# A change to a kernel

A Trainium2 kernel in Tile for eight cores. Each change is traced through the code before it is run; then its result is given, and at the end why.

## The inputs

From the reference program:

~~~python
kernel_name = 'mk_adj_preln_d1_adj_r2_febfc6'
_drawn_inputs = setup_float32
def setup_float32(seed: int=0):
    np.random.seed(seed)
    _w = jnp.asarray
    def _rec_inputs():
        import jax
        import jax.numpy as jnp
        _gk = jax.random.key(0)
        x = -0.0005207 + 1.001 * jax.random.normal(jax.random.fold_in(_gk, 1), (4096, 128), jnp.float32)
        _w = (1.0 + jnp.arange(4096, dtype=jnp.float32)) ** (-0.5)
        _w = _w / _w.mean()
        _pij = jnp.clip(0.000976562 * _w[:, None] * _w[None, :], 0.0, 1.0)
        _a = jax.random.uniform(jax.random.fold_in(_gk, 2), (4096, 4096)) < _pij
        _a = jnp.logical_or(_a, jnp.eye(4096, dtype=bool))
        _af = _a.astype(jnp.float32)
        adj = _af
        return (x, adj)
    x, adj = _rec_inputs()
    def _L0_gnn_setup():
        import jax, jax.numpy as jnp
        import numpy as np
        EPS = 1e-08
        NEG = -10000000000.0
        def _l2norm(v):
            n = jnp.sqrt(jnp.sum(v * v, axis=-1, keepdims=True))
            return v / jnp.maximum(n, EPS)
        key = jax.random.key(0)
        k1, k2, k3 = jax.random.split(key, 3)
        N, M, D = (4096, 4096, 128)
        x = jax.random.normal(k1, (N, D), dtype=jnp.float32)
        y = jax.random.normal(k2, (M, D), dtype=jnp.float32)
        adj = (jax.random.uniform(k3, (N, M)) < 0.02).astype(jnp.float32)
        adj = adj.at[jnp.arange(N), jnp.arange(N) % M].set(1.0)
        return {'x': x, 'y': y, 'adj': adj}
    _L0_gnn_all = _L0_gnn_setup()
    _L0_gnn_in = {k: v for k, v in _L0_gnn_all.items() if k in ('y',)}
    del _L0_gnn_all
    return {'x': x, 'adj': adj, 'L0_gnn_y': _L0_gnn_in['y']}
def setup_float32(seed=0):
    import zlib
    import numpy as np
    out = dict(_drawn_inputs(seed))
    spreads = {}
    factors = {}
    for name, (base, spread) in spreads.items():
        noise = np.random.default_rng([zlib.crc32(name.encode()), seed]).standard_normal(out[name].shape)
        drawn = base * np.exp(spread * noise) if base else spread * noise
        out[name] = jnp.asarray(drawn.astype(out[name].dtype))
    for name, factor in factors.items():
        out[name] = (out[name] * factor).astype(out[name].dtype)
    return out
def setup_inputs():
    return {k: jnp.asarray(v).astype(jnp.bfloat16) for k, v in setup_float32(0).items()}
~~~

## The kernel

This version passes the check below.

~~~python
from concourse import mybir
from concourse.masks import make_identity
from concourse.kernels.custom_comms.mesh import tile_mesh_allgather_device
BF = mybir.dt.bfloat16
F32 = mybir.dt.float32
ALU = mybir.AluOpType
ACTF = mybir.ActivationFunctionType
N, D, R = 4096, 128, 8
Q = N // R
J = Q // 128
T = N // 128
NY = 4
TY = T // NY
NA = 8
TA = T // NA
def input_shard_spec():
    return {
        "x": (("core_a", "core_b", "hbm"), None),
        "adj": (("core_a", "core_b", "hbm"), None),
    }
def kernel(tc, ins, outs):
    nc = tc.nc
    with (
        tc.sbuf_pool(name="const", bufs=1) as cp,
        tc.sbuf_pool(name="work", bufs=10) as wp,
        tc.psum_pool(name="ps_acc", bufs=1) as pacc,
        tc.psum_pool(name="ps_s", bufs=3) as pss,
        tc.psum_pool(name="ps_m", bufs=2) as psm,
    ):
        with tc.manual_schedule():
            body(tc, nc, ins["x"], ins["adj"], ins["L0_gnn_y"], outs[0], cp, wp, pacc, pss, psm)
def body(tc, nc, x, adj, y, out, cp, wp, pacc, pss, psm):
    x_sb = cp.tile([128, J, D], BF, name="x_sb")
    kT = [cp.tile([128, 1, TY * 128], BF, name=f"kT{c}") for c in range(NY)]
    adjT = [cp.tile([128, TA, Q], BF, name=f"adjT{c}") for c in range(NA)]
    yb = [cp.tile([128, TY, D + 1], BF, name=f"yb{c}") for c in range(NY)]
    nc.sync.dma_start(out=x_sb[:], in_=x[:, :].rearrange("(p j) d -> p j d", j=J))
    def load_y(c):
        nc.sync.dma_start_transpose(out=kT[c][:], in_=y[c * TY * 128:(c + 1) * TY * 128, :])
    def load_adj(c):
        nc.sync.dma_start_transpose(out=adjT[c][:], in_=adj[:, c * TA * 128:(c + 1) * TA * 128])
    load_y(0)
    load_y(1)
    load_adj(0)
    load_adj(1)
    load_y(2)
    load_adj(2)
    load_adj(3)
    load_y(3)
    for a in range(4, NA):
        load_adj(a)
    nc.scalar.preload_act_table_set("natural_log_exp_and_others")
    zeros = cp.tile([128, Q], BF, name="zeros")
    nc.vector.memset(zeros[:], 0.0)
    ident = cp.tile([128, 128], BF, name="ident")
    make_identity(nc, ident[:])
    ones = cp.tile([128, 1], BF, name="ones")
    nc.gpsimd.memset(ones[:], 1.0)
    mean_w = cp.tile([128, 128], F32, name="mean_w")
    nc.gpsimd.memset(mean_w[:], 0.5 / N)
    half = cp.tile([128, TY], F32, name="half")
    nc.gpsimd.memset(half[:], -0.5)
    for c in range(NY):
        nc.gpsimd.memset(yb[c][:, :, D:D + 1], 1.0)
    st = cp.tile([128, J, 6], F32, name="st")
    mv = cp.tile([128, J, 2], F32, name="mv")
    veps = cp.tile([128, J], F32, name="veps")
    vs = cp.tile([128, J], F32, name="vs")
    ss = cp.tile([128, J], F32, name="ss")
    lnq = cp.tile([128, J], F32, name="lnq")
    rq = cp.tile([128, J], F32, name="rq")
    cc = cp.tile([128, J, D], BF, name="cc")
    cs = cp.tile([128, J, D], BF, name="cs")
    qn = cp.tile([128, J, D], BF, name="qn")
    qT = cp.tile([128, 128, J], BF, name="qT")
    sq = [cp.tile([128, TY * 128], BF, name=f"sq{c}") for c in range(NY)]
    ssk = pacc.tile([128, T], F32, name="ssk")
    ssm = cp.tile([128, T], F32, name="ssm")
    lnk = cp.tile([128, TY], F32, name="lnk")
    rk = cp.tile([128, T], F32, name="rk")
    accA = pacc.tile([128, 2, D + 1], F32, name="accA")
    accB = pacc.tile([128, 2, D + 1], F32, name="accB")
    acc = [accA[:, 0], accA[:, 1], accB[:, 0], accB[:, 1]]
    yps = {}
    def warm(n):
        w = pss.tile([128, Q], F32, name="s_ps", tag="s")
        for _ in range(n):
            nc.tensor.matmul(w[:], zeros[:, 0:128], zeros[:], start=True, stop=True)
    def square(c, eng, lo=0, hi=TY):
        s = slice(lo * 128, hi * 128)
        eng.tensor_mul(sq[c][:, s], kT[c][:, 0, s], kT[c][:, 0, s])
    def key_sums(c, lo=0, hi=TY):
        for u in range(lo, hi):
            t = c * TY + u
            nc.tensor.matmul(ssk[:, t:t + 1], sq[c][:, u * 128:(u + 1) * 128], ones[:], start=True, stop=True)
        s = slice(c * TY + lo, c * TY + hi)
        nc.vector.tensor_scalar_max(ssm[:, s], ssk[:, s], 1e-16)
        return s
    def key_norms(c, lo=0, hi=TY):
        s = key_sums(c, lo, hi)
        nc.gpsimd.tensor_tensor(rk[:, s], ssm[:, s], half[:, 0:hi - lo], ALU.pow)
    def y_transpose(c, lo=0, hi=TY):
        if lo == 0:
            yps[c] = psm.tile([128, TY, 128], BF, name="yps", tag="m")
        for u in range(lo, hi):
            nc.tensor.transpose(yps[c][:, u, :], kT[c][:, 0, u * 128:(u + 1) * 128], ident[:])
    warm(8)
    for j in range(J):
        nc.vector.bn_stats(st[:, j, :], x_sb[:, j, :])
    for j in range(J):
        nc.vector.bn_aggr(mv[:, j, :], st[:, j, :])
    for j in range(J):
        nc.vector.tensor_scalar(cc[:, j, :], x_sb[:, j, :], mv[:, j, 0:1], 0.0, ALU.subtract, ALU.max)
        nc.scalar.activation(cs[:, j, :], cc[:, j, :], ACTF.Square, accum_out=ss[:, j:j + 1])
    nc.vector.tensor_scalar_add(veps[:], mv[:, :, 1], 1e-5)
    h0 = TY // 2
    square(0, nc.gpsimd, 0, h0)
    square(0, nc.vector, h0, TY)
    nc.vector.tensor_scalar_mul(vs[:], veps[:], 1e-16)
    nc.vector.tensor_max(ss[:], ss[:], vs[:])
    nc.scalar.activation(lnq[:], ss[:], ACTF.Ln, scale=65536.0)
    nc.scalar.activation(rq[:], lnq[:], ACTF.Exp, scale=-0.5)
    y_transpose(0)
    s0 = key_sums(0)
    nc.scalar.activation(lnk[:], ssm[:, s0], ACTF.Ln)
    nc.scalar.activation(rk[:, s0], lnk[:], ACTF.Exp, scale=-0.5)
    y_transpose(1)
    warm(2)
    square(1, nc.vector, 0, h0)
    qps = pss.tile([128, 2 * J, 128], BF, name="qps", tag="s")
    for j in range(J):
        if j < 3:
            nc.vector.tensor_scalar(qn[:, j, :], cc[:, j, :], rq[:, j:j + 1], 256.0, ALU.mult, ALU.mult)
        else:
            nc.scalar.activation(rq[:, j:j + 1], rq[:, j:j + 1], ACTF.Copy, scale=256.0)
            nc.scalar.activation(qn[:, j, :], cc[:, j, :], ACTF.Copy, scale=rq[:, j:j + 1])
    for j in range(J):
        nc.tensor.transpose(qps[:, j, :], qn[:, j, :], ident[:])
    qv = qT[:].rearrange("d p j -> d j p")
    nc.vector.tensor_copy(qv[:, :, 0:64], qps[:, 0:J, 0:64])
    nc.scalar.activation(qv[:, :, 64:128], qps[:, 0:J, 64:128], ACTF.Copy)
    warm(1)
    nc.vector.tensor_copy(yb[0][:, :, 0:D], yps.pop(0)[:])
    qTf = qT[:].rearrange("d p j -> d (p j)")
    es, ps_ = {}, {}
    def scores(t):
        s_ps = pss.tile([128, Q], F32, name="s_ps", tag="s")
        u = t % TY
        nc.tensor.matmul(s_ps[:], kT[t // TY][:, 0, u * 128:(u + 1) * 128], qTf, start=True, stop=True)
        e = wp.tile([128, Q], BF, name="e")
        nc.scalar.activation(e[:], s_ps[:], ACTF.Exp, scale=rk[:, t:t + 1])
        es[t] = e
    def mask(t):
        p = wp.tile([128, 128, J], BF, name="p")
        nc.vector.tensor_mul(p[:].rearrange("k p j -> k (p j)"), es.pop(t)[:], adjT[t // TA][:, t % TA, :])
        ps_[t] = p
    def pv(t, js=range(J)):
        p = ps_[t]
        for j in js:
            nc.tensor.matmul(acc[j], p[:, :, j], yb[t // TY][:, t % TY, :],
                             start=(t == 0 and j % 2 == 0), stop=(t == T - 1), skip_group_check=True)
    def y_evac(c):
        nc.vector.tensor_copy(yb[c][:, :, 0:D], yps.pop(c)[:])
    base = cp.tile([128, J, D], F32, name="base")
    rstd = cp.tile([128, J], F32, name="rstd")
    ysum = cp.tile([128, TA, D], F32, name="ysum")
    ymean = cp.tile([128, D], F32, name="ymean")
    def residual(j):
        nc.vector.scalar_tensor_tensor(base[:, j, :], cc[:, j, :], rstd[:, j:j + 1], x_sb[:, j, :], ALU.mult, ALU.add)
    def sum_y(c, i):
        v = yb[c][:, i * TA:(i + 1) * TA, 0:D]
        if c == 0 and i == 0:
            nc.gpsimd.tensor_copy(ysum[:], v)
        else:
            nc.gpsimd.tensor_add(ysum[:], ysum[:], v)
    def mean_y():
        nc.gpsimd.tensor_add(ysum[:, 0:2], ysum[:, 0:2], ysum[:, 2:4])
        nc.gpsimd.tensor_add(ysum[:, 0], ysum[:, 0], ysum[:, 1])
        ymb = psm.tile([128, D], F32, name="ymb", tag="m")
        nc.tensor.matmul(ymb[:], mean_w[:], ysum[:, 0], start=True, stop=True)
        nc.vector.tensor_copy(ymean[:], ymb[:])
    square_at = {5: 2, 16: 3}
    norms_at = {6: 2, 17: 3}
    yt_at = {7: (2, 0, 4), 8: (2, 4, 8), 18: (3, 0, 4), 19: (3, 4, 8)}
    evac_at = {2: 1, 10: 2, 21: 3}
    sum_at = {1: (0, 0), 2: (0, 1), 4: (1, 0), 7: (1, 1), 10: (2, 0), 11: (2, 1), 21: (3, 0), 22: (3, 1)}
    square(1, nc.vector, h0, TY)
    scores(0)
    scores(1)
    key_norms(1)
    nc.gpsimd.tensor_tensor(rstd[:], veps[:], half[:, 0:J], ALU.pow)
    nc.gpsimd.tensor_scalar_mul(rstd[:], rstd[:], 0.5)
    TAIL = 3
    for t in range(T):
        if t + 2 < T:
            scores(t + 2)
        if t in square_at:
            square(square_at[t], nc.vector)
        if t in norms_at:
            key_norms(norms_at[t])
        mask(t)
        if t in evac_at:
            y_evac(evac_at[t])
        if t in yt_at:
            y_transpose(*yt_at[t])
        if 0 < t <= T - TAIL:
            pv(t - 1)
        if t in sum_at:
            sum_y(*sum_at[t])
        if 12 <= t < 12 + J:
            residual(t - 12)
        if t == 26:
            mean_y()
    for js in ((0, 1), (2, 3)):
        for t in range(T - TAIL, T):
            pv(t, js)
    mine = cp.tile([128, J * D], BF, name="mine")
    every = cp.tile([128, R, J * D], BF, name="every")
    z = cp.tile([128, J], F32, name="z")
    r = cp.tile([128, J], F32, name="r")
    base2 = cp.tile([128, J, D], F32, name="base2")
    for i, a in enumerate((accA, accB)):
        s = slice(2 * i, 2 * i + 2)
        nc.vector.tensor_scalar(r[:, s], a[:, :, D], 1e-6, 2.0, ALU.max, ALU.mult)
        nc.vector.tensor_scalar(z[:, s], a[:, :, D], 1e-6, None, ALU.is_lt)
        nc.vector.reciprocal(r[:, s], r[:, s])
        for j in (2 * i, 2 * i + 1):
            nc.vector.scalar_tensor_tensor(base2[:, j, :], ymean[:], z[:, j:j + 1], base[:, j, :], ALU.mult, ALU.add)
        for j in (2 * i, 2 * i + 1):
            nc.vector.scalar_tensor_tensor(mine[:, j * D:(j + 1) * D], acc[j][:, 0:D], r[:, j:j + 1], base2[:, j, :], ALU.mult, ALU.add)
    tile_mesh_allgather_device(tc, every[:], mine[:], "R p f -> S p R f", replica_groups=[list(range(8))])
    nc.sync.dma_start(out=out[:, :].rearrange("(r p j) d -> p r (j d)", p=128, j=J), in_=every[:])
~~~

## The check

Each version is built for the chip and then run in the instruction-level simulator with its race detector on. The run must end, and the outputs must be finite and agree with the reference within bounds. A version can fail by a data race, a semaphore race, a deadlock, NaN or inf, wrong values, a read of memory that it has not written, or a refusal by the build. The simulator fills memory that was never written with NaN and refuses most reads of bytes that still belong to an earlier tile. Tile gives a tile its slot at its first write; tiles of one tag take their slots in the order in which the code first writes them, while other ready work may be reordered; a deadlock over slots is found when the kernel is built. The race detector takes semaphore waits and drains, with what follows from them, as order. Queue order serves between TensorE's matmuls and transposes, except in the row-tile case below; on another engine it does not order a compute instruction's write after an earlier compute instruction's read, whatever the distance. It also counts as data races, when nothing orders them, two engines on one PSUM bank and 32-partition quadrant, reads included; two matmuls from different row tiles of one tiling mode into one bank and quadrant; and two Pool instructions in which different Q7 cores both read or both write the same 16 partitions, the cores being counted from each operand's start partition. A wait on an engine's compute instruction covers its earlier compute instructions. Most reads of SBUF or PSUM bytes last written under another tensor's name are refused, padding included.

## Change 1, to the kernel above

~~~diff
--- before.py
+++ after.py
@@ -1,3 +1,4 @@
+import math
 from concourse import mybir
 from concourse.masks import make_identity
 from concourse.kernels.custom_comms.mesh import tile_mesh_allgather_device
@@ -13,6 +14,8 @@
 TY = T // NY
 NA = 8
 TA = T // NA
+LAG = [4, 3, 2, 1]
+TINY = 2.0 ** -60
 def input_shard_spec():
     return {
         "x": (("core_a", "core_b", "hbm"), None),
@@ -39,15 +42,9 @@
         nc.sync.dma_start_transpose(out=kT[c][:], in_=y[c * TY * 128:(c + 1) * TY * 128, :])
     def load_adj(c):
         nc.sync.dma_start_transpose(out=adjT[c][:], in_=adj[:, c * TA * 128:(c + 1) * TA * 128])
-    load_y(0)
-    load_y(1)
-    load_adj(0)
-    load_adj(1)
-    load_y(2)
-    load_adj(2)
-    load_adj(3)
-    load_y(3)
-    for a in range(4, NA):
+    for c in range(NY):
+        load_y(c)
+    for a in range(NA):
         load_adj(a)
     nc.scalar.preload_act_table_set("natural_log_exp_and_others")
     zeros = cp.tile([128, Q], BF, name="zeros")
@@ -57,11 +54,15 @@
     ones = cp.tile([128, 1], BF, name="ones")
     nc.gpsimd.memset(ones[:], 1.0)
     mean_w = cp.tile([128, 128], F32, name="mean_w")
-    nc.gpsimd.memset(mean_w[:], 0.5 / N)
+    nc.gpsimd.memset(mean_w[:], TINY / N)
+    fall = cp.tile([128, D + 1], BF, name="fall")
+    nc.gpsimd.memset(fall[:, D:D + 1], 2.0 * TINY)
+    ln256 = cp.tile([128, 1], F32, name="ln256")
+    nc.gpsimd.memset(ln256[:], 8 * math.log(2.0))
     half = cp.tile([128, TY], F32, name="half")
     nc.gpsimd.memset(half[:], -0.5)
     for c in range(NY):
-        nc.gpsimd.memset(yb[c][:, :, D:D + 1], 1.0)
+        nc.gpsimd.memset(yb[c][:, :, D:D + 1], 2.0)
     st = cp.tile([128, J, 6], F32, name="st")
     mv = cp.tile([128, J, 2], F32, name="mv")
     veps = cp.tile([128, J], F32, name="veps")
@@ -111,36 +112,34 @@
         nc.vector.bn_aggr(mv[:, j, :], st[:, j, :])
     for j in range(J):
         nc.vector.tensor_scalar(cc[:, j, :], x_sb[:, j, :], mv[:, j, 0:1], 0.0, ALU.subtract, ALU.max)
-        nc.scalar.activation(cs[:, j, :], cc[:, j, :], ACTF.Square, accum_out=ss[:, j:j + 1])
+        if j < 3:
+            nc.scalar.activation(cs[:, j, :], cc[:, j, :], ACTF.Square, accum_out=ss[:, j:j + 1])
     nc.vector.tensor_scalar_add(veps[:], mv[:, :, 1], 1e-5)
+    nc.vector.scalar_tensor_tensor(cs[:, 3, :], cc[:, 3, :], 1.0, cc[:, 3, :], ALU.mult, ALU.mult, accum_out=ss[:, 3:4])
+    nc.vector.tensor_scalar_mul(vs[:], veps[:], 1e-16)
     h0 = TY // 2
     square(0, nc.gpsimd, 0, h0)
-    square(0, nc.vector, h0, TY)
-    nc.vector.tensor_scalar_mul(vs[:], veps[:], 1e-16)
     nc.vector.tensor_max(ss[:], ss[:], vs[:])
     nc.scalar.activation(lnq[:], ss[:], ACTF.Ln, scale=65536.0)
-    nc.scalar.activation(rq[:], lnq[:], ACTF.Exp, scale=-0.5)
+    nc.scalar.activation(rq[:], lnq[:], ACTF.Exp, scale=-0.5, bias=ln256[:])
+    square(0, nc.vector, h0, TY)
     y_transpose(0)
-    s0 = key_sums(0)
-    nc.scalar.activation(lnk[:], ssm[:, s0], ACTF.Ln)
-    nc.scalar.activation(rk[:, s0], lnk[:], ACTF.Exp, scale=-0.5)
+    key_sums(0, 0, h0)
     y_transpose(1)
     warm(2)
-    square(1, nc.vector, 0, h0)
     qps = pss.tile([128, 2 * J, 128], BF, name="qps", tag="s")
-    for j in range(J):
-        if j < 3:
-            nc.vector.tensor_scalar(qn[:, j, :], cc[:, j, :], rq[:, j:j + 1], 256.0, ALU.mult, ALU.mult)
-        else:
-            nc.scalar.activation(rq[:, j:j + 1], rq[:, j:j + 1], ACTF.Copy, scale=256.0)
-            nc.scalar.activation(qn[:, j, :], cc[:, j, :], ACTF.Copy, scale=rq[:, j:j + 1])
+    nc.scalar.activation(qn[:, 3, :], cc[:, 3, :], ACTF.Copy, scale=rq[:, 3:4])
+    for j in range(3):
+        nc.vector.tensor_scalar(qn[:, j, :], cc[:, j, :], rq[:, j:j + 1], None, ALU.mult)
+    key_sums(0, h0, TY)
     for j in range(J):
         nc.tensor.transpose(qps[:, j, :], qn[:, j, :], ident[:])
-    qv = qT[:].rearrange("d p j -> d j p")
-    nc.vector.tensor_copy(qv[:, :, 0:64], qps[:, 0:J, 0:64])
-    nc.scalar.activation(qv[:, :, 64:128], qps[:, 0:J, 64:128], ACTF.Copy)
+    nc.scalar.activation(lnk[:], ssm[:, 0:TY], ACTF.Ln)
+    nc.scalar.activation(rk[:, 0:TY], lnk[:], ACTF.Exp, scale=-0.5)
+    hp = 64
+    nc.vector.tensor_copy(qT[:, 0:hp, :], qps[:, 0:J, 0:hp].rearrange("d j p -> d p j"))
+    nc.scalar.activation(qT[:, hp:128, :], qps[:, 0:J, hp:128].rearrange("d j p -> d p j"), ACTF.Copy)
     warm(1)
-    nc.vector.tensor_copy(yb[0][:, :, 0:D], yps.pop(0)[:])
     qTf = qT[:].rearrange("d p j -> d (p j)")
     es, ps_ = {}, {}
     def scores(t):
@@ -164,7 +163,8 @@
     base = cp.tile([128, J, D], F32, name="base")
     rstd = cp.tile([128, J], F32, name="rstd")
     ysum = cp.tile([128, TA, D], F32, name="ysum")
-    ymean = cp.tile([128, D], F32, name="ymean")
+    z = cp.tile([128, J], F32, name="z")
+    zd = cp.tile([128, J, 128], BF, name="zd")
     def residual(j):
         nc.vector.scalar_tensor_tensor(base[:, j, :], cc[:, j, :], rstd[:, j:j + 1], x_sb[:, j, :], ALU.mult, ALU.add)
     def sum_y(c, i):
@@ -173,60 +173,71 @@
             nc.gpsimd.tensor_copy(ysum[:], v)
         else:
             nc.gpsimd.tensor_add(ysum[:], ysum[:], v)
+    def empty_rows():
+        for i, a in enumerate((accA, accB)):
+            nc.vector.tensor_scalar(z[:, 2 * i:2 * i + 2], a[:, :, D], 1e-6, None, ALU.is_lt)
     def mean_y():
         nc.gpsimd.tensor_add(ysum[:, 0:2], ysum[:, 0:2], ysum[:, 2:4])
         nc.gpsimd.tensor_add(ysum[:, 0], ysum[:, 0], ysum[:, 1])
         ymb = psm.tile([128, D], F32, name="ymb", tag="m")
         nc.tensor.matmul(ymb[:], mean_w[:], ysum[:, 0], start=True, stop=True)
-        nc.vector.tensor_copy(ymean[:], ymb[:])
-    square_at = {5: 2, 16: 3}
-    norms_at = {6: 2, 17: 3}
-    yt_at = {7: (2, 0, 4), 8: (2, 4, 8), 18: (3, 0, 4), 19: (3, 4, 8)}
-    evac_at = {2: 1, 10: 2, 21: 3}
-    sum_at = {1: (0, 0), 2: (0, 1), 4: (1, 0), 7: (1, 1), 10: (2, 0), 11: (2, 1), 21: (3, 0), 22: (3, 1)}
-    square(1, nc.vector, h0, TY)
+        nc.vector.tensor_copy(fall[:, 0:D], ymb[:])
+    def add_fallback():
+        for j in range(J):
+            nc.tensor.matmul(acc[j], zd[:, j, :], fall[:], start=False, stop=False, skip_group_check=True)
     scores(0)
     scores(1)
+    square(1, nc.vector)
+    scores(2)
     key_norms(1)
+    y_evac(0)
+    y_transpose(2)
+    square(2, nc.vector)
+    y_evac(1)
+    key_norms(2)
+    y_transpose(3)
+    square(3, nc.vector)
+    y_evac(2)
+    key_norms(3)
     nc.gpsimd.tensor_tensor(rstd[:], veps[:], half[:, 0:J], ALU.pow)
     nc.gpsimd.tensor_scalar_mul(rstd[:], rstd[:], 0.5)
+    for c in range(NY - 1):
+        for i in range(TY // TA):
+            sum_y(c, i)
+    done = 0
     TAIL = 3
     for t in range(T):
-        if t + 2 < T:
-            scores(t + 2)
-        if t in square_at:
-            square(square_at[t], nc.vector)
-        if t in norms_at:
-            key_norms(norms_at[t])
+        if t + 3 < T:
+            scores(t + 3)
         mask(t)
-        if t in evac_at:
-            y_evac(evac_at[t])
-        if t in yt_at:
-            y_transpose(*yt_at[t])
-        if 0 < t <= T - TAIL:
-            pv(t - 1)
-        if t in sum_at:
-            sum_y(*sum_at[t])
+        if t == 2:
+            y_evac(3)
+            sum_y(3, 0)
+            sum_y(3, 1)
+        while done < min(t - LAG[t // 8] + 1, T - TAIL):
+            pv(done)
+            done += 1
+            if done == 16:
+                empty_rows()
         if 12 <= t < 12 + J:
             residual(t - 12)
-        if t == 26:
+        if 20 <= t < 20 + J:
+            nc.vector.tensor_scalar_mul(zd[:, t - 20, :], ident[:], z[:, t - 20:t - 19])
+        if t == 27:
             mean_y()
+        if t == 29:
+            add_fallback()
+    for t in range(done, T - TAIL):
+        pv(t)
     for js in ((0, 1), (2, 3)):
         for t in range(T - TAIL, T):
             pv(t, js)
     mine = cp.tile([128, J * D], BF, name="mine")
     every = cp.tile([128, R, J * D], BF, name="every")
-    z = cp.tile([128, J], F32, name="z")
     r = cp.tile([128, J], F32, name="r")
-    base2 = cp.tile([128, J, D], F32, name="base2")
     for i, a in enumerate((accA, accB)):
-        s = slice(2 * i, 2 * i + 2)
-        nc.vector.tensor_scalar(r[:, s], a[:, :, D], 1e-6, 2.0, ALU.max, ALU.mult)
-        nc.vector.tensor_scalar(z[:, s], a[:, :, D], 1e-6, None, ALU.is_lt)
-        nc.vector.reciprocal(r[:, s], r[:, s])
+        nc.vector.reciprocal(r[:, 2 * i:2 * i + 2], a[:, :, D])
         for j in (2 * i, 2 * i + 1):
-            nc.vector.scalar_tensor_tensor(base2[:, j, :], ymean[:], z[:, j:j + 1], base[:, j, :], ALU.mult, ALU.add)
-        for j in (2 * i, 2 * i + 1):
-            nc.vector.scalar_tensor_tensor(mine[:, j * D:(j + 1) * D], acc[j][:, 0:D], r[:, j:j + 1], base2[:, j, :], ALU.mult, ALU.add)
+            nc.vector.scalar_tensor_tensor(mine[:, j * D:(j + 1) * D], acc[j][:, 0:D], r[:, j:j + 1], base[:, j, :], ALU.mult, ALU.add)
     tile_mesh_allgather_device(tc, every[:], mine[:], "R p f -> S p R f", replica_groups=[list(range(8))])
     nc.sync.dma_start(out=out[:, :].rearrange("(r p j) d -> p r (j d)", p=128, j=J), in_=every[:])
~~~

### Trace

1. Hunks in order.
 - Constants `LAG`, `TINY` and `import math`.
 - Loads: same SP queue, all four `kT` and then all eight `adjT`.
 - Memsets: `mean_w` becomes TINY/N. New are `fall` [128,129] BF and `ln256` [128,1] F32. The ones column of `yb` becomes 2.0.
 - Query norm: `cs`/`ss` column 3 moves to VectorE with `accum_out`, and Exp takes a bias.
 - `key_sums(0)` is split in halves. The 256 factor is dropped from `qn`, and the `qT` copies are rearranged.
 - `z` moves up, `zd` is new, `ymean` and `base2` go.
 - Key work for c = 1..3 moves ahead of the loop. Scores run three ahead, and `pv` lags by `LAG`.
 - `empty_rows`, `add_fallback`: new traffic on banks accA and accB.
 - Epilogue shortened.

2. Loads. Every transposing load is still issued by `nc.sync`, so there is one descriptor stream; the Trainium skill (DMA: Bandwidth & Descriptors) names corruption only between different streams. Each `kT[c]` and `adjT[c]` is loaded once. `range(NY)` and `range(NA)` cover all of them.

3. Query norm. `ss[:,0:3]` is written by ScalarE and `ss[:,3:4]` by the VectorE `scalar_tensor_tensor(cs[:, 3, :], cc[:, 3, :], 1.0, cc[:, 3, :], ALU.mult, ALU.mult, accum_out=...)`. Both precede `tensor_max(ss, ss, vs)` in code, and `vs` is now computed before it. The elementwise result is cc². Does the accumulator sum? The intended value is sum(cc²). The printed lines do not show the builder's reduction rule for this form, so a product instead of a sum cannot be excluded, but nothing printed points to it. Operands are SBUF tensors from partition 0, with an fp32 accumulator column.

4. Scaling. lnq = ln(65536·ss), and exp(−0.5·lnq + ln 256) = 256/(256·√ss) = 1/√ss. Formerly rq = 1/(256√ss) was multiplied by 256 in `qn`. The values agree. `ln256` is memset before the read, and a [128,1] bias pointer is an ordinary ScalarE operand. `tensor_scalar(..., None, ALU.mult)` has the form of the earlier `is_lt` call.

5. `key_sums(0,0,4)` writes ssk columns 0..3, VectorE reads them, then PE writes columns 4..7 of the same bank. Could `start=True` destroy the first columns? It clears bits, not data, and those columns are already in `ssm`. The second `tensor_scalar_max` reads only 4..7. PE against VectorE on one bank is a same-tensor pair, which Tile serializes. The `lnk` activation follows both halves, so `ssm[:,0:8]` is complete.

6. `qT`. `qps[:, 0:J, 0:hp].rearrange("d j p -> d p j")` has shape [128,64,4], equal to `qT[:,0:64,:]`. The second half is 64:128. Transposes write j = 0..3, so only written bytes are read. The two engines reading one bank touch one tensor, which Tile orders.

7. PSUM slots, tag "s", three buffers: warm→0, warm→1, qps→2, warm→0, s0→1, then s1 and s2 take the slots of the last warm tile and of `qps`, each once it is released. At t=0 `scores(3)` takes s0's slot, freed by exp(0), emitted earlier. At t=28 `scores(31)` is the last. Every release precedes its reuse in code order, so no cycle arises.

8. Tag "m", two buffers: yps0, yps1; `y_transpose(2)` comes after `y_evac(0)`, `y_transpose(3)` after `y_evac(1)`, and `ymb` at t=27 after `y_evac(2)`. Closed. Banks: 3 + 3 + 2 = 8, unchanged.

9. The loop. t=0..3: limit ≤ 0, no pv. t=4: limit 1, `pv(0)` with start on j=0 and 2. t=7: done 4. t=8: limit 6, two pv calls. t=16: 15. t=17: 16, `empty_rows()`. t=24: limit 24. t=29: limit min(29,29), done 29. The tail then runs 29..31 for each bank pair. Every tile is used exactly once. At most about five `p` tiles are live against ten; `e` runs four ahead against ten.

10. `yb` readiness. `pv(0)` at t=4 follows `y_evac(0)`; `yb[3]` is evacuated at t=2, and `pv(24)` comes far later. `rk` groups 1..3 are written before the loop, ahead of `scores(8)` at t=5. `sum_y` covers (c,0),(c,1) for c=0..2 before the loop and c=3 at t=2; (0,0) still does the initial copy. `mean_y` at t=27 sees the full sum.

11. `empty_rows` reads column D of an open accumulation group. Is that a conflict with `pv(16)`? Tile tracks the read after pv(15) and the write after the read within one tensor. The Trainium skill (PSUM) says a synchronised read of a partial sum mid-group is allowed, and a VectorE read leaves the bits untouched. The matmuls carry `skip_group_check=True`; whether the builder objects to the read is not shown.

12. Does a half-count `z` give wrong values? After 16 tiles, z=1 for a row without neighbours in keys 0..2047. Such a row gains at most 2^-59 in the denominator and 2^-60·mean in the numerator. If it has later neighbours, its denominator is about 0.7 or more, so the addition vanishes. If wholly empty, the ratio is TINY·mean/(2·TINY) = mean/2, as before. For the drawn adjacency the diagonal makes every row non-empty, so the reciprocal is finite.

13. `add_fallback`. `zd[:, j]` = ident·z[:,j], written at t=20..23 after z at t=17. `fall[:,0:D]` is written at t=27 and column D by the memset. All 129 columns are written before t=29. zd is diagonal, so row m receives z[m]·fall[m]. Both operands are BF, 129 fp32 columns fit one bank, and start=False adds to elements whose bits pv set. 2^-60 fits bf16's exponent range, and 2^-72 in `mean_w` is normal fp32.

14. Epilogue. The denominator holds 2·Σp through the 2.0 column, so `reciprocal` equals the old 1/(2Σp). `base` was written at t=12..15 from `rstd`. One PSUM tensor input remains per VectorE instruction. With `base2` and `ymean` gone (2560 bytes) against `zd` and `fall` (about 1.3 KiB), space shrinks.

15. Pool work. New memsets and `key_norms` all start at partition 0 on 128 partitions, so core ownership coincides. Dependencies between them are Tile's.

16. Weighing. No fault is established. The riskiest new access is the mid-group read in `empty_rows`, closed by same-bank ordering between PE and VectorE; the unseen reduction rule of `accum_out` on `scalar_tensor_tensor` is the other residual doubt. The forecast is a pass.

Verdict before the run: it passes the check (chance of passing: 85 in 100).

### Result

The version passed the check.

## Why change 1 passed

A near version read memory that it had not written, or went out of bounds:

~~~text
concourse.bass_interp.WorkerFailure: Worker process crashed during simulation: 1 (exit code 1), 2 (exit code 1), 3 (exit code 1), 4 (exit code 1), 5 (exit code 1), 6 (exit code 1), 7 (exit code 1), 8 (exit code 1)
Worker 1 raised RuntimeError: Attempt to read data for sbuf tensor yb3_127 (id: 22) accessed memory that's uninitialized
(The other workers' errors are in this exception's `raised`, and on stderr.)
~~~

From that version to this one:

~~~diff
--- before.py
+++ after.py
@@ -202,5 +202,5 @@
     nc.gpsimd.tensor_tensor(rstd[:], veps[:], half[:, 0:J], ALU.pow)
     nc.gpsimd.tensor_scalar_mul(rstd[:], rstd[:], 0.5)
-    for c in range(NY):
+    for c in range(NY - 1):
         for i in range(TY // TA):
             sum_y(c, i)
@@ -213,4 +213,6 @@
         if t == 2:
             y_evac(3)
+            sum_y(3, 0)
+            sum_y(3, 1)
         while done < min(t - LAG[t // 8] + 1, T - TAIL):
             pv(done)
@@ -233,6 +235,9 @@
     mine = cp.tile([128, J * D], BF, name="mine")
     every = cp.tile([128, R, J * D], BF, name="every")
-    for j in range(J):
-        nc.vector.scalar_tensor_tensor(mine[:, j * D:(j + 1) * D], acc[j][:, 0:D], acc[j][:, D:D + 1], base[:, j, :], ALU.divide, ALU.add)
+    r = cp.tile([128, J], F32, name="r")
+    for i, a in enumerate((accA, accB)):
+        nc.vector.reciprocal(r[:, 2 * i:2 * i + 2], a[:, :, D])
+        for j in (2 * i, 2 * i + 1):
+            nc.vector.scalar_tensor_tensor(mine[:, j * D:(j + 1) * D], acc[j][:, 0:D], r[:, j:j + 1], base[:, j, :], ALU.mult, ALU.add)
     tile_mesh_allgather_device(tc, every[:], mine[:], "R p f -> S p R f", replica_groups=[list(range(8))])
     nc.sync.dma_start(out=out[:, :].rearrange("(r p j) d -> p r (j d)", p=128, j=J), in_=every[:])
~~~

The easiest break was `yb[3]`. Before the loop only `y_evac(0)`, `y_evac(1)` and `y_evac(2)` stand; `y_evac(3)` comes at `t == 2`. Until then the memset has filled only column `D` of `yb[3]`. `sum_y(3, i)` reads `yb[c][:, i * TA:(i + 1) * TA, 0:D]`, and Tile orders a read only after writes that the code has already issued.

The near version looped `for c in range(NY)`, so both `sum_y(3, i)` calls preceded `y_evac(3)`. Its message, an uninitialized read of `yb3_127`, fits that. The message names no instruction, but only `sum_y` and `pv` read `yb`, and every `pv` that reads `yb[3]` comes after `y_evac(3)`; the epilogue lines that also differ do not touch `yb[3]`. Here the loop is `range(NY - 1)`, and `sum_y(3, 0)` and `sum_y(3, 1)` follow `y_evac(3)`. The rule comes from the message and the check's NaN-fill and unwritten-read rule.

The rest holds. The first `pv` of that chunk, `pv(24)`, comes at `t == 25`, after the evacuation. `mean_y` at `t == 27` sees all eight `sum_y` calls, the first of them a copy. `fall` is fully written before `add_fallback` at `t == 29`, and `zd` is written at `t` 20 to 23 from a `z` computed at `t == 17`. For a row empty over all 32 tiles the ratio is TINY·mean over 2·TINY, half the mean as before.

On a chip. No chip run of this version is shown, and a pass in the simulator leaves that open.

The trace in hindsight. The forecast was right. Step 10 decided it: "c=3 at t=2" places `sum_y(3, ...)` after `y_evac(3)`, though step 16 ranked another access as riskiest.

One false count, harmless. Step 9 says "`e` runs four ahead"; `scores(t + 3)` runs three ahead of `mask(t)`, so four `e` tiles are live against ten. Step 1 also overstates a move, harmlessly: for `c = 1` the squares and `key_norms(1)` stood before the loop already, and only `y_evac(1)` and the `sum_y(1, ...)` calls moved out of it.

The pass settles two open doubts for this build: step 3's reduction rule of `accum_out` on `scalar_tensor_tensor` agreed with the reference, and step 11's mid-group read in `empty_rows` was accepted. Both rested on behaviour that is not printed. The empty-row fallback value is not run, since the diagonal leaves no wholly empty row.

To carry over. When a reduction over chunks is hoisted ahead of a loop, check for each chunk that the write of the bytes it reads stands earlier in the code; a memset of one column does not cover the rest.
